# Modulated differential attention block followed by a routed expert feed-forward

A Trainium2 kernel in raw Bass, and a series of changes to it. Each change is traced through the code, then its result is given.

The kernel runs 16 attention groups of four sub-heads through a software pipeline in which each engine has its own program and hand-written semaphores order everything. For each group Sync loads split queries and keys, Tensor computes max tiles and score units, Vector reduces and splits the maxima, Scalar takes exponentials, and Pool applies the causal mask. Tensor then multiplies by the values into bank 6, Scalar copies the result to `OTS`, Tensor transposes it into bank 7, and `normalise` on Vector writes one of two halves of `U1`. `head_difference` on Pool adds the two maps of each head into `U`, and `s_u1` and `s_u` count these last two steps. After the groups, Tensor applies the low-pass matrix to `U`, and normalisation, the output projection and the expert layers follow.

## The inputs

The reference program's inputs, by name, type and shape:

~~~text
L0_attn_query: float32 [2, 512, 256]
L0_attn_Wq: float32 [256, 256]
L0_attn_Wk: float32 [256, 256]
L0_attn_Wv: float32 [256, 256]
L0_attn_Wout: float32 [256, 256]
L0_attn_lambda_q1: float32 [8]
L0_attn_lambda_k1: float32 [8]
L0_attn_lambda_q2: float32 [8]
L0_attn_lambda_k2: float32 [8]
L0_attn_rms_weight: float32 [16]
L0_ffn_gate_weight: float32 [8, 256]
L0_ffn_w_gate: float32 [8, 176, 256]
L0_ffn_w_up: float32 [8, 176, 256]
L0_ffn_w_down: float32 [8, 256, 176]
L0_ffn_sw_gate: float32 [352, 256]
L0_ffn_sw_up: float32 [352, 256]
L0_ffn_sw_down: float32 [256, 352]
L0_c: float32 [2, 256]
L0_wmod: float32 [256, 1536]
~~~

## The kernel

This version passes the check below. Parts that the changes do not touch are left out, as marked.

~~~python
from contextlib import ExitStack
import math
import numpy as np
import concourse.bass as bass
from concourse import mybir
F32 = mybir.dt.float32
BF16 = mybir.dt.bfloat16
U32 = mybir.dt.uint32
ALU = mybir.AluOpType
ACT = mybir.ActivationFunctionType
AX = mybir.AxisListType
P = 128
B, T, E = 2, 512, 256
H = 16
D = E // H // 2
NT = T // P
KC = E // P
SUBS = 2 * H
GS = 4
NG = B * SUBS // GS
GB = NG // B
NX, F = 8, 176
FS = 2 * F
ROUTED = NX * F // P
NF = -(-(NX * F + FS) // P)
PARTS = 3
STACK = PARTS * PARTS * D
ROWS = STACK + PARTS
VW = 32
LAMBDA_INIT = 0.8 - 0.6 * math.exp(-0.3 * 12)
EPS = 1e-5
QUARTER = 1 / math.sqrt(2 * D)
ROOT_MAX = 2.0 ** 64 * (1 - 2.0 ** -24)
MEAN_MAX = 2.0 ** 124 * (1 - 2.0 ** -23)
UNITS = GS + 1
MASKS = 2 * GS + 1
ITEMS = NT * GS + 1
SENDS = (PARTS, PARTS * PARTS)
RING = 4
SEG = {0: (0, 512), 1: (512, 384), 3: (896, 128)}
class Group:
    def __init__(self, off, base=None):
        self.static = base is None
        self.slot, self.par = off % RING, off % 2
        self.n = off if base is None else base * RING + off
        self.round = off // RING if base is None else base + off // RING
    def valid(self):
        return not self.static or 0 <= self.n < NG
def wait(engine, sem, value):
    if isinstance(value, int) and value <= 0:
        return
    engine.wait_ge(sem, value)
def item_number(g, k):
    if g.static and g.n == 0:
        return k if k < 4 else k - 1
    return g.n * ITEMS - 1 + k
def transpose_number(g):
    if g.static and g.n == NG - 1:
        return NG * ITEMS - 1
    return (g.n + 1) * ITEMS - 1 + 4
def item_bank(g, k):
    if g.static and g.n == 0:
        return (k if k < 4 else k - 1) % 2
    return (g.par + k + 1) % 2
def attention_block(nc, x, c_t, w_mod, w_qkv, w_out, rms_w, lam, w_router, w_gate, w_up, w_down,
                    rope, low_pass, causal, ident, ident_b, picks, out):
    q_stack = nc.dram_tensor("q_parts", (B, KC, PARTS, D, H, T), BF16, kind="Internal").ap()
    k_stack = nc.dram_tensor("k_parts", (B, KC, PARTS, PARTS, D, H, T), BF16, kind="Internal").ap()
    with ExitStack() as ctx:
        def sb(name, shape, dt=F32):
            return ctx.enter_context(nc.sbuf_tensor(name, shape, dt))
        def sem(name):
            return ctx.enter_context(nc.semaphore(name))
        X = sb("X", [P, B * NT, E])
        XN = sb("XN", [P, B * NT, E])
        HT = sb("HT", [P, B, KC, T])
        WQKV = sb("WQKV", [P, KC, 5 * E])
        WO = sb("WO", [P, KC, E])
        WOS = sb("WOS", [P, KC, E])
        WG = sb("WG", [P, KC, NF * P])
        WU = sb("WU", [P, KC, NF * P])
        WD = sb("WD", [P, NF, E])
        LP = sb("LP", [P, NT, T])
        CAUSAL = sb("CAUSAL", [P, T])
        ID = sb("ID", [P, P])
        IDB = sb("IDB", [P, P], BF16)
        PICK = sb("PICK", [PARTS * NX, ROUTED * P], BF16)
        V = sb("V", [P, NG, NT, VW])
        U = sb("U", [P, NG, NT, 2 * 2 * D])
        VS = sb("VS", [P, 2, NT, 2, VW])
        OTS = sb("OTS", [P, 2, T])
        U1 = sb("U1", [P, 2, NT * GS, 2 * D])
        RZ = sb("RZ", [P, NT * 2, 2])
        JUNK = sb("JUNK", [P, T])
        JUNKM = sb("JUNKM", [P, 2, T], BF16)
        MX = sb("MX", [P, 2, GS * NT])
        MR = sb("MR", [P, 2, GS * NT])
        NM = sb("NM", [P, 2, PARTS, GS * NT], BF16)
        NMT = sb("NMT", [PARTS * GS * NT, 2, P], BF16)
        GAB = sb("GAB", [P, B, 2, E])
        MOD = sb("MOD", [P, 4, KC, B])
        STAT = sb("STAT", [P, B * NT, 6])
        MV = sb("MV", [P, B * NT, 2])
        RSTD = sb("RSTD", [P, B * NT])
        CT = sb("CT", [P, KC, B])
        SC = sb("SC", [P, KC, B])
        LAM = sb("LAM", [P, 4, D])
        LV = sb("LV", [P, 8])
        RMSW = sb("RMSW", [P, KC])
        WR = sb("WR", [P, KC, NX])
        IOTA = sb("IOTA", [P, NX])
        MHALF = sb("MHALF", [P, NT * H])
        MS = sb("MS", [P, B * NT, H])
        MSF = sb("MSF", [P, B * NT, H])
        CWT = sb("CWT", [PARTS * NX, B, T], BF16)
        ROUTE = sb("ROUTE", [P, 10, B * NT, NX])
        RIDX = sb("RIDX", [P, B * NT, NX], U32)
        CWP = sb("CWP", [P, B * NT, PARTS, NX], BF16)
        R1 = sb("R1", [P, 2 * UNITS * 1024])
        WMOD = R1[:, 0:3072].rearrange("p (k n) -> p k n", k=KC)
        ROPE = R1[:, 3072:5120].rearrange("p (a t) -> p a t", a=4)
        TMP = R1[:, 5120:8192].rearrange("p (r a t) -> p r a t", r=2, a=3)
        PRT = R1[:, 8192:9728].bitcast(BF16).rearrange("p (r a t) -> p r a t", r=2, a=PARTS)
        PT = R1[:, :].rearrange("p (r u n) -> p r u n", r=2, u=UNITS)
        R2 = sb("R2", [P, 8192])
        QS = R2[:, 0:4096].bitcast(BF16).rearrange("p (r s t) -> p r s t", r=RING, s=GS)
        KS = R2[:, 4096:8192].bitcast(BF16).rearrange("p (r s t) -> p r s t", r=RING, s=GS)
        FEAT = [R[:, 0:NF * T].rearrange("p (c t) -> p c t", c=NF) for R in (R1, R2)]
        AT2 = U[:, :, :, :].rearrange("p g b n -> p (g b n)")
        SQ = R1[:, 0:2048].rearrange("p (i n) -> p i n", n=E)
        CL = R1[:, 2048:4096].rearrange("p (i n) -> p i n", n=E)
        AN = XN
        AT = R2[:, 0:B * KC * T].rearrange("p (b k t) -> p b k t", b=B, k=KC)
        MT = U[:, :, :, :].rearrange("p g b n -> p (g b n)").rearrange("p (a t) -> p a t", a=4)
        PS = ctx.enter_context(nc.psum_tensor("PS", [P, 8, 512], F32))
        UNIT = [PS[:, 0:2, :].rearrange("p a n -> p (a n)"), PS[:, 2:4, :].rearrange("p a n -> p (a n)")]
# ... lines 137 to 172 left out
        s_pve = sem("pv_copied")
        s_ot = sem("output_transposed")
        s_rz = sem("norm_chain")
        s_u1 = sem("normalised_heads")
        s_u = sem("head_difference")
        s_lp = sem("low_pass_ready")
        s_cl = sem("low_pass_clamped")
# ... lines 180 to 206 left out
        def load_group(sp, g):
            wait(sp, s_unit, (g.n - RING + 1) * UNITS)
            half = g.round % 2 if g.static else None
            qv = q_stack.rearrange("b m p d s t -> (b m) (p d) s t")
# ... lines 211 to 219 left out
        def send_max(sp, g):
            wait(sp, s_itf, transpose_number(g) + 1)
            n = GS * NT
            for p in range(PARTS):
                sp.dma_start(QS[STACK + p:STACK + p + 1, g.slot].rearrange("o s (b t) -> o (s b) t", t=P),
                             NMT[p * n:(p + 1) * n, g.par, :]).then_inc(s_nmx[g.slot], 16)
        @block.sync
        def _(sp):
            sp.dma_start(X[:, :, :], x.rearrange("b (n p) e -> p (b n) e", p=P)).then_inc(s_x, 16)
            sp.dma_start(WQKV[:, :, :], w_qkv).then_inc(s_wqkv, 16)
            sp.dma_start(ROPE, rope).then_inc(s_rope, 16)
            sp.dma_start(CAUSAL[:, :], causal).then_inc(s_att, 16)
            sp.dma_start(LP[:, :, :], low_pass).then_inc(s_att, 16)
            sp.dma_start(WO[:, :, :], w_out).then_inc(s_att, 16)
            sp.dma_start(WG[:, :, :], w_gate).then_inc(s_moe, 16)
            sp.dma_start(WU[:, :, :], w_up).then_inc(s_moe, 16)
            sp.dma_start(WD[:, :, :], w_down).then_inc(s_moe, 16)
            for n in range(4 * B):
                b, m, side = n // 4, n // 2 % 2, n % 2
                for p in range(PARTS):
                    if p == 0:
                        sp.wait_ge(s_cut, 2 * n + 1)
                    elif p == 1:
                        sp.wait_ge(s_cut, 2 * n + 2)
                    else:
                        sp.wait_ge(s_res, 2 * n + 2)
                    src = PRT[:, n % 2, p, :]
                    if side == 0:
                        sp.dma_start(q_stack[b, m, p].rearrange("d s t -> (d s) t"), src).then_inc(s_stk[side], 16)
                    else:
                        for r in range(PARTS):
                            sp.dma_start(k_stack[b, m, p, r].rearrange("d s t -> (d s) t"),
                                         src).then_inc(s_stk[side], 16)
            for side in range(2):
                sp.wait_ge(s_stk[side], 16 * SENDS[side] * 2 * B)
            sp.wait_ge(s_ones, 1)
            for g in range(RING):
                load_group(sp, Group(g))
            send_max(sp, Group(0))
            send_max(sp, Group(1))
            with sp.Fori(0, (NG - RING) // RING) as i:
                for u in range(RING):
                    load_group(sp, Group(u + RING, i))
                    send_max(sp, Group(u + 2, i))
            send_max(sp, Group(NG - 2))
            send_max(sp, Group(NG - 1))
            for i in range(B * NT):
                sp.wait_ge(s_fo, i + 1)
                sp.dma_start(out.rearrange("b (n p) e -> p (b n) e", p=P)[:, i, :], X[:, i, :]).then_inc(s_out, 16)
            sp.wait_ge(s_out, 16 * B * NT)
        def act_step(act, g):
            prev = Group(0)
            if g.valid():
                for u in range(UNITS):
                    act.wait_ge(s_unit, g.n * UNITS + u + 1)
                    if u == 0:
                        wait(act, s_pv, g.n - 1)
                    nc.scalar.activation(PT[:, g.par, u, :], UNIT[(g.par + u) % 2], ACT.Exp).then_inc(s_exp, 1)
        def act_copy_values(act, g):
            act.wait_ge(s_pv, g.n + 1)
            wait(act, s_ot, g.n - 1)
            nc.scalar.copy(OTS[:, g.par, :], PS[:, 6, :]).then_inc(s_pve, 1)
        @block.scalar
        def _(act):
            act.dma_start(CT[:, :, :], c_t).then_inc(s_cst, 16)
            act.dma_start(WMOD, w_mod).then_inc(s_cst, 16)
            act.dma_start(ID[:, :], ident).then_inc(s_misc, 16)
            act.dma_start(IDB[:, :], ident_b).then_inc(s_misc, 16)
            act.dma_start(PICK[:, :], picks).then_inc(s_misc, 16)
            act.dma_start(LAM[:, :, :], lam.rearrange("p (a d) -> p a d", a=4)).then_inc(s_misc, 16)
            act.dma_start(RMSW[:, :], rms_w).then_inc(s_misc, 16)
            act.dma_start(WR[:, :, :], w_router).then_inc(s_misc, 16)
            act.wait_ge(s_cst, 32)
            nc.scalar.activation(SC[:, :, :], CT[:, :, :], ACT.Tanh, scale=0.5).then_inc(s_tanhc, 1)
            for b in range(B):
                act.wait_ge(s_modp, 2 + b)
                nc.scalar.copy(GAB[:, b].rearrange("p a n -> p (a n)"), PS[:, 5 + b, :]).then_inc(s_modv, 1)
            act.wait_ge(s_dot, 2)
            nc.scalar.activation(LV[:, 2:4], LV[:, 0:2], ACT.Exp).then_inc(s_lam, 1)
            for n in range(4 * B):
                act.wait_ge(s_rx, n + 1)
                if n >= 2:
                    act.wait_ge(s_stk[n % 2], 16 * SENDS[n % 2] * (n // 2))
                nc.scalar.copy(PRT[:, n % 2, 0, :], TMP[:, n % 2, 0, :]).then_inc(s_cut, 1)
                act.wait_ge(s_res, 2 * n + 1)
                nc.scalar.copy(PRT[:, n % 2, 1, :], TMP[:, n % 2, 1, :]).then_inc(s_cut, 1)
            for n in range(B * NT // 2):
                b = n // 2
                act.wait_ge(s_vp, n + 1)
                for j in range(2):
                    nc.scalar.copy(V[:, b * GB:(b + 1) * GB, n % 2 * 2 + j, 0:VW],
                                   PS[:, n, j * E:(j + 1) * E].rearrange("p (g w) -> p g w", w=VW)
                                   ).then_inc(s_vr, 1)
            act_step(act, Group(0))
            act_step(act, Group(1))
            act_copy_values(act, Group(0))
            with act.Fori(0, 3) as i:
                for u in range(RING):
                    act_step(act, Group(u + 2, i))
                    act_copy_values(act, Group(u + 1, i))
            for n in (14, 15):
                act_step(act, Group(n))
                act_copy_values(act, Group(n - 1))
            act_copy_values(act, Group(NG - 1))
            for n in range(B * NT):
                act.wait_ge(s_cl, n + 1)
                nc.scalar.activation(SQ[:, n, :], CL[:, n, :], ACT.Square, scale=QUARTER).then_inc(s_sq, 1)
            for n in range(B * KC):
                act.wait_ge(s_at, n + 1)
                nc.scalar.copy(AT[:, n // KC, n % KC, :], PS[:, 4 + n, :]).then_inc(s_atc, 1)
            act.wait_ge(s_le, 1)
            nc.scalar.activation(ROUTE[:, 1], ROUTE[:, 0], ACT.Exp).then_inc(s_lx, 1)
            for b in range(B):
                act.wait_ge(s_cwt, b + 1)
                nc.scalar.copy(CWT[:, b, :], PS[0:PARTS * NX, 6 + b, 0:T // 2].bitcast(BF16)).then_inc(s_cwc, 1)
            for n in range(B * NF):
                act.wait_ge(s_gu, n + 1)
                if n >= 2:
                    act.wait_ge(s_guf, n - 1)
                nc.scalar.activation(MT[:, n % 2, :], PS[:, n % 2 * 3, :], ACT.Tanh, scale=0.5).then_inc(s_th, 1)
        def inverse_root(pool, count, v):
            pool.wait_ge(s_pin, count)
            nc.gpsimd.tensor_tensor(v, v, MHALF[:, 0:v.shape[1]], ALU.pow).then_inc(s_pow, 1)
        def stage_values(pool, g):
            wait(pool, s_pv, g.n - 1)
            nc.gpsimd.tensor_copy(VS[:, g.par, :, :, 0:2 * D],
                                  V[:, bass.ds(g.n, 1), :, :].rearrange("p o b (h d) -> p (o b) h d", h=2)
                                  ).then_inc(s_vs, 1)
        def mask_group(pool, g):
            for u in range(GS):
                pool.wait_ge(s_exp, g.n * UNITS + u + 1)
                a = PT[:, g.par, u, :].rearrange("p (a n) -> p a n", a=2)[:, :, 0:P]
                pool.sem_inc(s_seen, 1)
                for v, pat in ((a, [[0, 2], [1, P]]), (PT[:, g.par, u, 896:1024], [[1, P]])):
                    nc.gpsimd.affine_select(out=v, in_=v, pattern=pat, compare_op=ALU.is_ge, fill=0.0,
                                            base=0, channel_multiplier=-1).then_inc(s_msk, 1)
            pool.wait_ge(s_exp, g.n * UNITS + UNITS)
            pool.sem_inc(s_seen, 1)
            v = PT[:, g.par, GS, :].rearrange("p (a n) -> p a n", a=GS)[:, :, 0:P]
            nc.gpsimd.affine_select(out=v, in_=v, pattern=[[0, GS], [1, P]], compare_op=ALU.is_ge, fill=0.0,
                                    base=0, channel_multiplier=-1).then_inc(s_msk, 1)
        def head_difference(pool, g):
            pool.wait_ge(s_u1, g.n + 1)
            v = U1[:, g.par].rearrange("p (b i) d -> p b i d", i=2)
            nc.gpsimd.tensor_tensor(U[:, bass.ds(g.n, 1), :, :].rearrange("p o b (h d) -> p (o b h) d", h=2),
                                    v[:, :, 0, :], v[:, :, 1, :], ALU.add).then_inc(s_u, 1)
        @block.gpsimd
        def _(pool):
            nc.gpsimd.memset(VS[:, :, :, :, :], 0.0).then_inc(s_vinit, 1)
            nc.gpsimd.memset(MHALF[:, :], -0.5).then_inc(s_u, 1)
            pool.wait_ge(s_u, 1)
            pool.wait_ge(s_vinit, 1)
            nc.gpsimd.memset(VS[:, :, :, :, 2 * D:2 * D + 1], 1.0).then_inc(s_vinit, 1)
            pool.wait_ge(s_vinit, 2)
            nc.gpsimd.memset(KS[64:96, :, :, :], 1.0).then_inc(s_ones, 1)
            pool.wait_ge(s_ones, 1)
            nc.gpsimd.iota(IOTA[:, :], pattern=[[1, NX]], base=0, channel_multiplier=0,
                           allow_small_or_imprecise_dtypes=True).then_inc(s_ones, 1)
            inverse_root(pool, 1, RSTD[:, :])
            for n in range(4 * B):
                r = n % 2
                pool.wait_ge(s_cut, 2 * n + 1)
                nc.gpsimd.tensor_tensor(TMP[:, r, 1, :], TMP[:, r, 0, :], PRT[:, r, 0, :],
                                        ALU.subtract).then_inc(s_res, 1)
                pool.wait_ge(s_cut, 2 * n + 2)
                pool.wait_ge(s_res, 2 * n + 1)
                nc.gpsimd.tensor_tensor(PRT[:, r, 2, :], TMP[:, r, 1, :], PRT[:, r, 1, :],
                                        ALU.subtract).then_inc(s_res, 1)
            pool.wait_ge(s_modv, B)
            g = GAB[:, :, :, :].rearrange("p b a n -> p (b a n)")
            up = AT2[:, 0:2 * B * E]
            low = AT2[:, 2 * B * E:4 * B * E]
            nc.gpsimd.tensor_scalar(up, g, 0.0, None, ALU.is_ge).then_inc(s_gate, 1)
            nc.gpsimd.tensor_scalar(low, g, 0.25, None, ALU.max).then_inc(s_gate, 1)
            pool.wait_ge(s_gate, 2)
            nc.gpsimd.tensor_tensor(low, low, up, ALU.mult).then_inc(s_gate, 1)
            nc.gpsimd.tensor_scalar(g, g, -0.25, None, ALU.min).then_inc(s_gate, 1)
            nc.gpsimd.tensor_scalar(up, up, -1.0, 1.0, ALU.mult, ALU.add).then_inc(s_gate, 1)
            pool.wait_ge(s_gate, 5)
            nc.gpsimd.tensor_tensor(g, g, up, ALU.mult).then_inc(s_gate, 1)
            pool.wait_ge(s_gate, 6)
            nc.gpsimd.tensor_tensor(g, g, low, ALU.add).then_inc(s_gate, 1)
            pool.wait_ge(s_gate, 7)
            pool.wait_ge(s_vr, B * NT)
            pool.wait_ge(s_vinit, 2)
            for n in range(2):
                stage_values(pool, Group(n))
                mask_group(pool, Group(n))
            with pool.Fori(0, 3) as i:
                for u in range(RING):
                    stage_values(pool, Group(u + 2, i))
                    mask_group(pool, Group(u + 2, i))
                    head_difference(pool, Group(u, i))
            for n in (14, 15):
                stage_values(pool, Group(n))
                mask_group(pool, Group(n))
                head_difference(pool, Group(n - 2))
            head_difference(pool, Group(14))
            head_difference(pool, Group(15))
            for b in range(B):
                inverse_root(pool, 2 + b, MS[:, b * NT:(b + 1) * NT, :].rearrange("p n h -> p (n h)"))
            inverse_root(pool, 4, RSTD[:, :])
        def max_tile(dve, g, k):
# ... lines 423 to 431 left out
            dve.sem_inc(s_seen, 1)
            nc.vector.tensor_tensor_reduce(out=JUNKM[:, item_bank(g, k), 0:w], in0=bank[:, 0:w], in1=CAUSAL[:, T - w:T], scale=1.0,
                                           scalar=-3.0e38, op0=ALU.add, op1=ALU.max,
                                           accum_out=MX[:, g.par, j:j + 1]).then_inc(s_itf, 1)
        def copy_max(dve, g, n, bank):
            q = (g.par + 1) % 2
            if g.static:
                h = g.n - 3
                if h >= 0:
                    dve.wait_ge(s_nmx[h % RING], 48 * (h // RING + 1))
            else:
                dve.wait_ge(s_nmx[(g.slot + 1) % RING], g.round * 48 if g.slot < 3 else g.round * 48 + 48)
            nc.vector.tensor_copy(NMT[:, q, :], bank[0:PARTS * GS * NT, 0:P // 2].bitcast(BF16)).then_inc(s_itf, 1)
        def split_max(dve, g):
            last = item_number(g, ITEMS - 1)
            dve.wait_ge(s_itf, last + 1)
            nm = NM[:, g.par]
            nc.vector.tensor_scalar(nm[:, 0, :], MX[:, g.par], -1.0, None, ALU.mult).then_inc(s_mxc, 1)
            dve.wait_ge(s_mxc, g.n * 3 + 1)
            nc.vector.scalar_tensor_tensor(out=MR[:, g.par], in0=MX[:, g.par], scalar=-1.0, in1=nm[:, 0, :],
                                           op0=ALU.mult, op1=ALU.subtract).then_inc(s_mxc, 1)
            dve.wait_ge(s_mxc, g.n * 3 + 2)
            nc.vector.tensor_copy(nm[:, 1, :], MR[:, g.par]).then_inc(s_mxc, 1)
            dve.wait_ge(s_mxc, g.n * 3 + 3)
            nc.vector.tensor_tensor(nm[:, 2, :], MR[:, g.par], nm[:, 1, :], ALU.subtract).then_inc(s_split, 1)
        def normalise(dve, g):
            dve.wait_ge(s_ot, g.n + 1)
            o = PS[:, 7, :].rearrange("p (b w) -> p b w", w=VW)
            rz = RZ[:, :, :].rearrange("p b i -> p (b i)")
            nc.vector.reciprocal(rz, o[:, :, 2 * D]).then_inc(s_rz, 1)
            dve.wait_ge(s_rz, g.n * 2 + 1)
            nc.vector.tensor_scalar(RZ[:, :, 1], RZ[:, :, 1], LV[:, 5:6], None, ALU.mult).then_inc(s_rz, 1)
            dve.wait_ge(s_rz, g.n * 2 + 2)
            wait(dve, s_u, g.n)
            nc.vector.tensor_tensor(U1[:, g.par], o[:, :, 0:2 * D],
                                    rz.unsqueeze(2).to_broadcast([P, NT * GS, 2 * D]), ALU.mult).then_inc(s_u1, 1)
        def dve_step(dve, g_max, g_norm):
            for k in range(ITEMS):
                if g_max.valid():
                    max_tile(dve, g_max, k)
                if k == 8 and g_norm.valid():
                    normalise(dve, g_norm)
            if g_max.valid():
                split_max(dve, g_max)
        @block.vector
        def _(dve):
            chain, powers = [0], [0]
            def link(ins):
                chain[0] += 1
                ins.then_inc(s_dv, 1)
                dve.wait_ge(s_dv, chain[0])
            def layer_norm():
                for n in range(B * NT):
                    last = nc.vector.bn_stats(STAT[:, n, :], X[:, n, :])
                link(last)
                for n in range(B * NT):
                    last = nc.vector.bn_aggr(MV[:, n, :], STAT[:, n, :])
                link(last)
                nc.vector.tensor_scalar(RSTD[:, :], MV[:, :, 1], EPS, None, ALU.add).then_inc(s_pin, 1)
                powers[0] += 1
                dve.wait_ge(s_pow, powers[0])
                for n in range(B * NT):
                    nc.vector.tensor_scalar(XN[:, n, :], X[:, n, :], MV[:, n, 0:1], RSTD[:, n:n + 1],
                                            ALU.subtract, ALU.mult).then_inc(s_ln, 1)
            def modulate(first_count, which):
                for n in range(B * KC):
                    b, k = n // KC, n % KC
                    dve.wait_ge(s_tr, first_count + n + 1)
                    nc.vector.tensor_scalar(HT[:, b, k, :], PS[:, (4 if which else 0) + n, :],
                                            MOD[:, 2 * which + 1, k, b:b + 1], MOD[:, 2 * which, k, b:b + 1],
                                            ALU.mult, ALU.add).then_inc(s_ht, 1)
            dve.wait_ge(s_tanhc, 1)
            link(nc.vector.scalar_tensor_tensor(out=SC[:, :, :], in0=SC[:, :, :], scalar=1.0, in1=CT[:, :, :],
                                                op0=ALU.add, op1=ALU.mult))
            nc.vector.tensor_scalar(SC[:, :, :], SC[:, :, :], 0.5, None, ALU.mult).then_inc(s_sc, 1)
            dve.wait_ge(s_misc, 96)
            for i in range(2):
                nc.vector.tensor_tensor_reduce(out=JUNK[:, 16 * i:16 * i + D], in0=LAM[:, 2 * i, :],
                                               in1=LAM[:, 2 * i + 1, :], scale=1.0, scalar=0.0, op0=ALU.mult,
                                               op1=ALU.add, accum_out=LV[:, i:i + 1]).then_inc(s_dot, 1)
            dve.wait_ge(s_x, 16)
            layer_norm()
            dve.wait_ge(s_lam, 1)
            link(nc.vector.tensor_tensor(LV[:, 4:5], LV[:, 3:4], LV[:, 2:3], ALU.subtract))
            link(nc.vector.tensor_scalar(LV[:, 5:6], LV[:, 4:5], -LAMBDA_INIT, None, ALU.add))
            dve.wait_ge(s_modp, 1)
            link(nc.vector.tensor_copy(MOD[:, :, :, :], PS[:, 7, 0:4 * KC * B].rearrange(
                "p (a k b) -> p a k b", a=4, k=KC)))
            for a in (1, 3):
                last = nc.vector.tensor_scalar(MOD[:, a], MOD[:, a], 1.0, None, ALU.add)
            link(last)
            modulate(0, 0)
            dve.wait_ge(s_att, 48)
            for k in range(KC):
                nc.vector.tensor_scalar(WOS[:, k, :], WO[:, k, :], RMSW[:, k:k + 1], 1.0 - LAMBDA_INIT,
                                        ALU.mult, ALU.mult)
            dve.wait_ge(s_rope, 16)
            for n in range(4 * B):
                r, side = n % 2, n % 2
                dve.wait_ge(s_proj, n + 1)
                if n >= 2:
                    dve.wait_ge(s_res, 2 * n - 2)
# ... lines 534 to 543 left out
            with dve.Fori(0, 3) as i:
                for u in range(RING):
                    dve_step(dve, Group(u + 4, i), Group(u, i))
            dve.wait_ge(s_it, NG * ITEMS)
            copy_max(dve, Group(NG), None, PS[:, 4 + (NG * ITEMS - 1) % 2, :])
            for n in range(12, 16):
                normalise(dve, Group(n))
# ... lines 551 to 584 left out
            R = [ROUTE[:, i] for i in range(10)]
            lg = PS[:, 0, 0:B * NT * NX].rearrange("p (n e) -> p n e", e=NX)
            def wide(a):
                return a.to_broadcast([P, B * NT, NX])
# ... lines 589 to 635 left out
        def pe_max_tile(pe, g, k):
            n, bank = item_number(g, k), 4 + item_bank(g, k)
            if k == 4:
                if g.static and g.n == 0:
                    return
                pe.wait_ge(s_split, g.n)
                wait(pe, s_itf, n - 1)
                pe.sem_inc(s_seen, 1)
                pe_transpose_max(pe, (g.par + 1) % 2, bank)
                return
            if k == 0:
                pe.wait_ge(s_ld[g.slot], (g.round + 1) * 64)
            wait(pe, s_itf, n - 1)
            j = k if k < 4 else k - 1
            s, tb = j // NT, j % NT
# ... lines 651 to 653 left out
        def pe_transpose_max(pe, par, bank):
            nc.tensor.transpose(PS[0:PARTS * GS * NT, bank, 0:P // 2].bitcast(BF16),
                                NM[:, par].rearrange("p a n -> p (a n)"), IDB[:, :]).then_inc(s_it, 1)
        def pe_unit(pe, g, u):
            if u == 0:
                pe.wait_ge(s_nmx[g.slot], (g.round + 1) * 48)
            wait(pe, s_exp, g.n * UNITS + u - 1)
            o = UNIT[(g.par + u) % 2]
            if u < GS:
                for j, (at, w) in SEG.items():
                    last = nc.tensor.matmul(o[:, at:at + w], KS[0:ROWS, g.slot, u, j * P:(j + 1) * P],
                                            QS[0:ROWS, g.slot, u, T - w:T], start=True, stop=True)
            else:
                for s in range(GS):
                    last = nc.tensor.matmul(o[:, 2 * P * s:2 * P * (s + 1)], KS[0:ROWS, g.slot, s, 2 * P:3 * P],
                                            QS[0:ROWS, g.slot, s, 2 * P:T], start=True, stop=True)
            last.then_inc(s_unit, 1)
        def pe_values(pe, g, j):
            if j == 0:
                pe.wait_ge(s_msk, (g.n + 1) * MASKS)
                pe.wait_ge(s_vs, g.n + 1)
                wait(pe, s_pve, g.n)
            for s in range(GS):
                if j == 2:
                    src = PT[:, g.par, GS, 2 * P * s:2 * P * (s + 1)]
                else:
                    at, w = SEG[j]
                    src = PT[:, g.par, s, at:at + w]
                last = nc.tensor.matmul(PS[VW * s:VW * (s + 1), 6, j * P:T], VS[:, g.par, j, s // 2, :], src,
                                        start=(j == 0), stop=(j == 2), skip_group_check=True)
            if j == 2:
                last.then_inc(s_pv, 1)
        def pe_transpose_values(pe, g):
            pe.wait_ge(s_pve, g.n + 1)
            wait(pe, s_u1, g.n)
            for tb in range(NT):
                last = nc.tensor.transpose(PS[:, 7, tb * P:(tb + 1) * P], OTS[:, g.par, tb * P:(tb + 1) * P], ID[:, :])
            last.then_inc(s_ot, 1)
        def pe_step(pe, g_max, g_unit, g_val, g_tr):
            k = 0
            for u in range(UNITS):
                if g_unit.valid():
                    pe_unit(pe, g_unit, u)
                for _ in range(4 if u < 2 else 3):
                    if g_max.valid():
                        pe_max_tile(pe, g_max, k)
                    k += 1
                if g_val.valid() and u < NT:
                    pe_values(pe, g_val, (0, 1, 3, 2)[u])
                if g_tr.valid() and u == 1:
                    pe_transpose_values(pe, g_tr)
        @block.tensor
        def _(pe):
            pe.wait_ge(s_sc, 1)
            for a, which in enumerate((0, 1, 3, 4)):
                for m in range(KC):
                    at = (a * KC + m) * B
                    for k in range(KC):
                        last = nc.tensor.matmul(PS[:, 7, at:at + B], WMOD[:, k, which * E + m * P:which * E + (m + 1) * P],
                                                SC[:, k, :], start=(k == 0), stop=(k == KC - 1))
            last.then_inc(s_modp, 1)
            for b in range(B):
                for k in range(KC):
                    last = nc.tensor.matmul(PS[:, 5 + b, :], SC[:, k, b:b + 1].to_broadcast([P, P]),
                                            WMOD[:, k, :].rearrange("p (a n) -> p a n", a=2)[:, :, 2 * E:3 * E],
                                            start=(k == 0), stop=(k == KC - 1))
                last.then_inc(s_modp, 1)
            def transposes(src, bank, b, k, count):
                for tb in range(NT):
                    last = nc.tensor.transpose(PS[:, bank, tb * P:(tb + 1) * P],
                                               src[:, b * NT + tb, k * P:(k + 1) * P], ID[:, :])
                last.then_inc(count, 1)
# ... lines 726 to 740 left out
                        last = nc.tensor.matmul(PS[:, 4 + 2 * (n % 2) + i, :], WQKV[:, k, at:at + P], HT[:, b, k, :],
                                                start=(k == 0), stop=(k == KC - 1))
                last.then_inc(s_proj, 1)
            for n in range(B * NT // 2):
                for j in range(2):
                    for k in range(KC):
                        tb = n % 2 * 2 + j
                        last = nc.tensor.matmul(PS[:, n, j * E:(j + 1) * E], HT[:, n // 2, k, tb * P:(tb + 1) * P],
                                                WQKV[:, k, 4 * E:5 * E], start=(k == 0), stop=(k == KC - 1))
                last.then_inc(s_vp, 1)
            pe.wait_ge(s_rot, 4 * B)
            pe.wait_ge(s_ones, 1)
            none = Group(-1)
            for g in range(2):
                for k in range(ITEMS):
                    pe_max_tile(pe, Group(g), k)
            pe.wait_ge(s_vr, B * NT)
            pe_step(pe, Group(2), Group(0), none, none)
            pe_step(pe, Group(3), Group(1), Group(0), none)
            with pe.Fori(0, 3) as i:
                for u in range(RING):
                    pe_step(pe, Group(u + 4, i), Group(u + 2, i), Group(u + 1, i), Group(u, i))
            last = NG * ITEMS - 1
            pe.wait_ge(s_split, NG)
            pe.wait_ge(s_itf, last - 1)
            pe_transpose_max(pe, (NG - 1) % 2, 4 + last % 2)
            pe_step(pe, none, Group(14), Group(13), Group(12))
            pe_step(pe, none, Group(15), Group(14), Group(13))
            pe_step(pe, none, none, Group(15), Group(14))
            pe_transpose_values(pe, Group(15))
            pe.wait_ge(s_u, NG + 1)
            pe.wait_ge(s_exp, NG * UNITS)
            pe.wait_ge(s_att, 48)
            for n in range(B * NT):
                b, tb = n // NT, n % NT
                for k in range(NT):
                    last = nc.tensor.matmul(PS[:, n // 2, n % 2 * E:(n % 2 + 1) * E], LP[:, k, tb * P:(tb + 1) * P],
                                            U[:, b * GB:(b + 1) * GB, k, :], start=(k == 0), stop=(k == NT - 1))
                last.then_inc(s_lp, 1)
            pe.wait_ge(s_u1, NG)
            pe.wait_ge(s_itf, NG * ITEMS)
            for n in range(B * KC):
                if n % KC == 0:
                    pe.wait_ge(s_an, (n // KC + 1) * NT)
                transposes(AN, 4 + n, n // KC, n % KC, s_at)
            for n in range(B * NT):
                b, tb = n // NT, n % NT
                pe.wait_ge(s_atc, (b + 1) * KC)
                for k in range(KC):
                    last = nc.tensor.matmul(PS[:, n // 2, n % 2 * E:(n % 2 + 1) * E], AT[:, b, k, tb * P:(tb + 1) * P],
                                            WOS[:, k, :], start=(k == 0), stop=(k == KC - 1))
                last.then_inc(s_op, 1)
            for n in range(B * KC):
                if n % KC == 0:
                    pe.wait_ge(s_ln, B * NT + (n // KC + 1) * NT)
                transposes(XN, 4 + n, n // KC, n % KC, s_tr)
            pe.wait_ge(s_ht, 2 * B * KC)
            for n in range(B * NT):
                b, tb = n // NT, n % NT
                for k in range(KC):
                    last = nc.tensor.matmul(PS[:, 0, n * NX:(n + 1) * NX], HT[:, b, k, tb * P:(tb + 1) * P],
                                            WR[:, k, :], start=(k == 0), stop=(k == KC - 1))
            last.then_inc(s_lg, 1)
            pe.wait_ge(s_cwp, 1)
            for b in range(B):
                for tb in range(NT):
                    last = nc.tensor.transpose(PS[0:PARTS * NX, 6 + b, tb * P // 2:(tb + 1) * P // 2].bitcast(BF16),
                                               CWP[:, b * NT + tb].rearrange("p a e -> p (a e)"), IDB[:, :])
                last.then_inc(s_cwt, 1)
            pe.wait_ge(s_cwc, B)
# ... lines 811 to 850 left out
def kernel(**inputs):
# ... lines 852 to 860 left out
    def experts(w, sw):
        w = np.concatenate([np.transpose(w, (2, 0, 1)).reshape(E, NX * F), sw.T], axis=1)
        return np.pad(w, ((0, 0), (0, NF * P - w.shape[1])))
    down = np.concatenate([np.transpose(a["ffn_w_down"], (0, 2, 1)).reshape(NX * F, E), a["ffn_sw_down"].T])
    lam = np.concatenate([a["attn_lambda_" + k] for k in ("q1", "k1", "q2", "k2")])
    arrays = {
        "x": a["attn_query"], "c_t": a["c"].T, "w_mod": a["wmod"],
        "w_qkv": np.concatenate([wq[:, order], wq[:, twin], wk[:, order], wk[:, twin], a["attn_Wv"]], axis=1),
        "w_out": a["attn_Wout"], "rms_w": np.tile(a["attn_rms_weight"], H), "lam": np.tile(lam[None, :], (P, 1)),
# ... lines 870 to 881 left out
    for name, v in arrays.items():
        v = np.ascontiguousarray(v)
        feed["in_" + name] = v
        args.append(nc.dram_tensor("in_" + name, v.shape, mybir.dt.from_np(v.dtype), kind="ExternalInput").ap())
    args.append(nc.dram_tensor("out", (B, T, E), F32, kind="ExternalOutput").ap())
# ... lines 887 to 890 left out
~~~

## The check

Each version is built for the chip and then run in the instruction-level simulator with its race detector on. The run must end, and the outputs must be finite and agree with the reference within bounds. A version can fail by a data race (a PSUM bank conflict among them), a semaphore race, a deadlock, NaN or inf, wrong values, a read of memory that it has not written, or a refusal by the build. The simulator fills memory that was never written with NaN and refuses most reads of bytes that still belong to an earlier tile.

## Change 1, to the kernel above

~~~diff
--- before.py
+++ after.py
@@ -462,7 +462,7 @@
             dve.wait_ge(s_rz, g.n * 2 + 1)
             nc.vector.tensor_scalar(RZ[:, :, 1], RZ[:, :, 1], LV[:, 5:6], None, ALU.mult).then_inc(s_rz, 1)
             dve.wait_ge(s_rz, g.n * 2 + 2)
-            wait(dve, s_u, g.n)
+            dve.wait_ge(s_u, g.n + 1)
             nc.vector.tensor_tensor(U1[:, g.par], o[:, :, 0:2 * D],
                                     rz.unsqueeze(2).to_broadcast([P, NT * GS, 2 * D]), ALU.mult).then_inc(s_u1, 1)
         def dve_step(dve, g_max, g_norm):
~~~

The change makes `normalise` wait unconditionally for `s_u` to reach `g.n + 1`, where it waited for `g.n` through a helper that skips a plain integer of zero or less. Two things are to be checked: whether Pool can always finish `head_difference` of the preceding group without needing the `normalise` that now waits for it, and whether the `s_u` count covers the last reader of the `U1` half that `normalise` overwrites.

`s_u` gets 1 from the `MHALF` memset and 1 from each `head_difference`, so `dve.wait_ge(s_u, g.n + 1)` asks for differences 0 to g-1; group 0 needs the memset alone. Pool runs the masks of g+1 before difference g-1. `normalise` has already waited for `s_ot` at g+1, and Tensor issues those transposes at u == 1, behind `pe_values` of g+1, which waits for `s_msk` at (g+2)*9. The masks are therefore done. Only `pool.wait_ge(s_u1, g.n + 1)` remains, and for difference g-1 it needs `normalise` through g-1, which is earlier on Vector. Before group 15, Pool goes from difference 13 straight to 14, which needs `normalise` of 14. No circle forms.

`U1[:, g.par]` has two halves, so the half written for g was last read by difference g-2. A count of g+1 includes that group and one more. Each difference's increment is attached to the reading instruction itself, so the read is finished before the write starts.

Verdict: it passes the check.

Result: the version passed the check.

## Change 2, to the kernel above

~~~diff
--- before.py
+++ after.py
@@ -277,7 +277,7 @@
                     nc.scalar.activation(PT[:, g.par, u, :], UNIT[(g.par + u) % 2], ACT.Exp).then_inc(s_exp, 1)
         def act_copy_values(act, g):
             act.wait_ge(s_pv, g.n + 1)
-            wait(act, s_ot, g.n - 1)
+            wait(act, s_ot, g.n)
             nc.scalar.copy(OTS[:, g.par, :], PS[:, 6, :]).then_inc(s_pve, 1)
         @block.scalar
         def _(act):
@@ -359,15 +359,15 @@
             nc.gpsimd.affine_select(out=v, in_=v, pattern=[[0, GS], [1, P]], compare_op=ALU.is_ge, fill=0.0,
                                     base=0, channel_multiplier=-1).then_inc(s_msk, 1)
         def head_difference(pool, g):
-            pool.wait_ge(s_u1, g.n + 1)
+            pool.wait_ge(s_u1, g.n + 2)
             v = U1[:, g.par].rearrange("p (b i) d -> p b i d", i=2)
             nc.gpsimd.tensor_tensor(U[:, bass.ds(g.n, 1), :, :].rearrange("p o b (h d) -> p (o b h) d", h=2),
                                     v[:, :, 0, :], v[:, :, 1, :], ALU.add).then_inc(s_u, 1)
         @block.gpsimd
         def _(pool):
             nc.gpsimd.memset(VS[:, :, :, :, :], 0.0).then_inc(s_vinit, 1)
-            nc.gpsimd.memset(MHALF[:, :], -0.5).then_inc(s_u, 1)
-            pool.wait_ge(s_u, 1)
+            nc.gpsimd.memset(MHALF[:, :], -0.5).then_inc(s_u, 2)
+            pool.wait_ge(s_u, 2)
             pool.wait_ge(s_vinit, 1)
             nc.gpsimd.memset(VS[:, :, :, :, 2 * D:2 * D + 1], 1.0).then_inc(s_vinit, 1)
             pool.wait_ge(s_vinit, 2)
@@ -500,6 +500,7 @@
                     nc.vector.tensor_scalar(HT[:, b, k, :], PS[:, (4 if which else 0) + n, :],
                                             MOD[:, 2 * which + 1, k, b:b + 1], MOD[:, 2 * which, k, b:b + 1],
                                             ALU.mult, ALU.add).then_inc(s_ht, 1)
+            nc.vector.memset(JUNKM[:, 0, 0:1], 0.0).then_inc(s_u1, 1)
             dve.wait_ge(s_tanhc, 1)
             link(nc.vector.scalar_tensor_tensor(out=SC[:, :, :], in0=SC[:, :, :], scalar=1.0, in1=CT[:, :, :],
                                                 op0=ALU.add, op1=ALU.mult))
@@ -685,7 +686,7 @@
                 last.then_inc(s_pv, 1)
         def pe_transpose_values(pe, g):
             pe.wait_ge(s_pve, g.n + 1)
-            wait(pe, s_u1, g.n)
+            pe.wait_ge(s_u1, g.n + 1)
             for tb in range(NT):
                 last = nc.tensor.transpose(PS[:, 7, tb * P:(tb + 1) * P], OTS[:, g.par, tb * P:(tb + 1) * P], ID[:, :])
             last.then_inc(s_ot, 1)
@@ -768,7 +769,7 @@
             pe_step(pe, none, Group(15), Group(14), Group(13))
             pe_step(pe, none, none, Group(15), Group(14))
             pe_transpose_values(pe, Group(15))
-            pe.wait_ge(s_u, NG + 1)
+            pe.wait_ge(s_u, NG + 2)
             pe.wait_ge(s_exp, NG * UNITS)
             pe.wait_ge(s_att, 48)
             for n in range(B * NT):
@@ -777,7 +778,7 @@
                     last = nc.tensor.matmul(PS[:, n // 2, n % 2 * E:(n % 2 + 1) * E], LP[:, k, tb * P:(tb + 1) * P],
                                             U[:, b * GB:(b + 1) * GB, k, :], start=(k == 0), stop=(k == NT - 1))
                 last.then_inc(s_lp, 1)
-            pe.wait_ge(s_u1, NG)
+            pe.wait_ge(s_u1, NG + 1)
             pe.wait_ge(s_itf, NG * ITEMS)
             for n in range(B * KC):
                 if n % KC == 0:
~~~

The change gives `s_u` an initial count of 2 and `s_u1` one from a new memset, raises several waits on both, and asks `act_copy_values` for one more `s_ot`. Two things are to be checked: whether `wait(dve, s_u, g.n)` in `normalise` still covers `head_difference` of group `g.n - 2` reading the same `U1` half, and whether the `s_ot` count is reachable before each `OTS` copy.

The `MHALF` memset puts `s_u` at 2 and each `head_difference` adds 1. `wait(dve, s_u, g.n)` therefore passes with differences 0 to g-3 done, while the half `U1[:, g.par]` is read by difference g-2. Up to group 14 another path covers that read: the transposes of g stand behind `pe_values` of g+1, which waits for masks that Pool runs after difference g-2.

Group 15 has no successor. Of Pool's work, its transposes follow nothing later than the masks of 15, and Pool runs the difference of group 13 after those masks. `normalise` of 15 waits for `s_u` at 15, which is 2 plus the 13 differences of groups 0 to 12. Vector may overwrite half 1 while Pool still reads it for group 13.

`act_copy_values` of g also waits for `s_pv` at g+1. Tensor issues the matmul that gives it at u == 3, after the transposes of g-1 at u == 1, and matmuls complete in order. `s_ot` at g is reachable, so only the `U1` overlap remains.

Verdict: it fails with a data race.

Result: the version failed with a data race.

~~~text
RaceCondition: Single-core race (core 0)
WRITE(U1) without proper synchronization with prior op READ(U1) which is Pool instruction #208, but this WRITE is only synchronized with Pool instructions through #207.
Prior Instruction I-1007 :  PL TensorTensor wait:S[normalised_heads]>=15 out=[dt.float32@U_set+1664:[[2048, 128], [1, 128]]] in=[dt.float32@U1_set+256:[[512, 128], [32, 8], [1, 16]], dt.float32@U1_set+272:[[512, 128], [32, 8], [1, 16]]] op=AluOpType.add  update:S[head_difference]++1
Current Instruction I-1873 : DVE TensorTensor wait:S[head_difference]>=15 out=[dt.float32@U1_set+256:[[512, 128], [1, 256]]] in=[dt.float32@PS_set+3584:[[4096, 128], [32, 16], [1, 16]], dt.float32@RZ_set:[[16, 128], [1, 16], [0, 16]]] op=AluOpType.mult  update:S[normalised_heads]++1
~~~

## Change 3, on top of change 1

~~~diff
--- before.py
+++ after.py
@@ -277,7 +277,7 @@
                     nc.scalar.activation(PT[:, g.par, u, :], UNIT[(g.par + u) % 2], ACT.Exp).then_inc(s_exp, 1)
         def act_copy_values(act, g):
             act.wait_ge(s_pv, g.n + 1)
-            wait(act, s_ot, g.n - 1)
+            wait(act, s_ot, g.n)
             nc.scalar.copy(OTS[:, g.par, :], PS[:, 6, :]).then_inc(s_pve, 1)
         @block.scalar
         def _(act):
@@ -359,15 +359,15 @@
             nc.gpsimd.affine_select(out=v, in_=v, pattern=[[0, GS], [1, P]], compare_op=ALU.is_ge, fill=0.0,
                                     base=0, channel_multiplier=-1).then_inc(s_msk, 1)
         def head_difference(pool, g):
-            pool.wait_ge(s_u1, g.n + 1)
+            pool.wait_ge(s_u1, g.n + 2)
             v = U1[:, g.par].rearrange("p (b i) d -> p b i d", i=2)
             nc.gpsimd.tensor_tensor(U[:, bass.ds(g.n, 1), :, :].rearrange("p o b (h d) -> p (o b h) d", h=2),
                                     v[:, :, 0, :], v[:, :, 1, :], ALU.add).then_inc(s_u, 1)
         @block.gpsimd
         def _(pool):
             nc.gpsimd.memset(VS[:, :, :, :, :], 0.0).then_inc(s_vinit, 1)
-            nc.gpsimd.memset(MHALF[:, :], -0.5).then_inc(s_u, 1)
-            pool.wait_ge(s_u, 1)
+            nc.gpsimd.memset(MHALF[:, :], -0.5).then_inc(s_u, 2)
+            pool.wait_ge(s_u, 2)
             pool.wait_ge(s_vinit, 1)
             nc.gpsimd.memset(VS[:, :, :, :, 2 * D:2 * D + 1], 1.0).then_inc(s_vinit, 1)
             pool.wait_ge(s_vinit, 2)
@@ -500,6 +500,7 @@
                     nc.vector.tensor_scalar(HT[:, b, k, :], PS[:, (4 if which else 0) + n, :],
                                             MOD[:, 2 * which + 1, k, b:b + 1], MOD[:, 2 * which, k, b:b + 1],
                                             ALU.mult, ALU.add).then_inc(s_ht, 1)
+            nc.vector.memset(JUNKM[:, 0, 0:1], 0.0).then_inc(s_u1, 1)
             dve.wait_ge(s_tanhc, 1)
             link(nc.vector.scalar_tensor_tensor(out=SC[:, :, :], in0=SC[:, :, :], scalar=1.0, in1=CT[:, :, :],
                                                 op0=ALU.add, op1=ALU.mult))
@@ -685,7 +686,7 @@
                 last.then_inc(s_pv, 1)
         def pe_transpose_values(pe, g):
             pe.wait_ge(s_pve, g.n + 1)
-            wait(pe, s_u1, g.n)
+            pe.wait_ge(s_u1, g.n + 1)
             for tb in range(NT):
                 last = nc.tensor.transpose(PS[:, 7, tb * P:(tb + 1) * P], OTS[:, g.par, tb * P:(tb + 1) * P], ID[:, :])
             last.then_inc(s_ot, 1)
@@ -768,7 +769,7 @@
             pe_step(pe, none, Group(15), Group(14), Group(13))
             pe_step(pe, none, none, Group(15), Group(14))
             pe_transpose_values(pe, Group(15))
-            pe.wait_ge(s_u, NG + 1)
+            pe.wait_ge(s_u, NG + 2)
             pe.wait_ge(s_exp, NG * UNITS)
             pe.wait_ge(s_att, 48)
             for n in range(B * NT):
~~~

The change starts `s_u` at 2 and `s_u1` at 1, raises most waits on them by one, and has `act_copy_values` wait for one more `s_ot`. Two things are to be checked: whether `normalise`, waiting for `g.n + 1`, follows the last `head_difference` that reads its `U1` half, and whether Tensor's late `s_u` and `s_u1` waits together order `normalise`'s bank 7 reads before the `AN` transposes.

`s_u` starts at 2 from the `MHALF` memset, so a wait for `g.n + 1` asks for differences 0 to g-2. `U1` has two halves, and the half written for g was last read by difference g-2, the last one counted. `s_u1` starts at 1 from the `JUNKM` memset, first on Vector's FIFO queue, so `pool.wait_ge(s_u1, g.n + 2)` means `normalise` of 0 to g.

Tensor waits for `s_u` at `NG + 2`, 18, which is all 16 differences. Difference 15 had waited for `s_u1` at 17, so `normalise` of 15 has finished with bank 7. `pe.wait_ge(s_u1, NG)` counts only 15 calls, but it stands behind the `s_u` wait in the same program, and the `AN` transposes into banks 4 to 7 follow both.

Within the groups, `pe.wait_ge(s_u1, g.n + 1)` counts `normalise` through g-1. The added `s_ot` is reachable: the transposes of g-1 at u == 1 precede the matmul at u == 3 that brings `s_pv` to g+1.

Verdict: it passes the check.

Result: the version passed the check.

## Change 4, to the kernel above

~~~diff
--- before.py
+++ after.py
@@ -359,7 +359,7 @@
             nc.gpsimd.affine_select(out=v, in_=v, pattern=[[0, GS], [1, P]], compare_op=ALU.is_ge, fill=0.0,
                                     base=0, channel_multiplier=-1).then_inc(s_msk, 1)
         def head_difference(pool, g):
-            pool.wait_ge(s_u1, g.n + 1)
+            pool.wait_ge(s_u1, g.n + 2)
             v = U1[:, g.par].rearrange("p (b i) d -> p b i d", i=2)
             nc.gpsimd.tensor_tensor(U[:, bass.ds(g.n, 1), :, :].rearrange("p o b (h d) -> p (o b h) d", h=2),
                                     v[:, :, 0, :], v[:, :, 1, :], ALU.add).then_inc(s_u, 1)
~~~

The change raises the `s_u1` wait in `head_difference` from `g.n + 1` to `g.n + 2`. Two things are to be checked: whether each `normalise` that Pool now waits for can run before the `s_u` increment held back behind that wait, and whether `s_u1` receives enough increments for every group's `head_difference` to pass, the last included.

`s_u1` starts at 0, so difference g now waits for `normalise` of 0 to g+1. `s_u` starts at 1, and `normalise` of g+1 waits for it at g+1, which is differences 0 to g-1, all earlier on Pool. The call also needs the transposes of g+1, which Tensor issues behind `pe_values` of g+2, and Pool runs the masks of g+2 before difference g. For g = 14 they stand behind `pe_values` of 15, and Pool runs the masks of 15 before difference 13. Through group 14 each awaited `normalise` can run while Pool holds the next `s_u` increment back.

The printed increments of `s_u1` are those in `normalise`: twelve calls in `dve.Fori(0, 3)` and four in `range(12, 16)`, 16 in all. Difference 15 waits for 17, and no group 16 exists to supply it.

Pool stops there, and `s_u` stays at 1 plus 15, which is 16. Tensor stands at `pe.wait_ge(s_u, NG + 1)`, which needs 17, so no low-pass matmul is issued and `s_lp` gets no increment. Pool waits for a call that is never made, Tensor waits for Pool, and the kernel cannot end.

Verdict: it deadlocks.

Result: the version deadlocked.

~~~text
DeadlockException: Deadlock detected!
simulate(): machine quiescent with 33 timeline(s) still parked — deadlock:
  core 0 I-1011: parked on SemWait { wait: SyncWait { sync_type: semaphore, id: 146, ant_name: Some("normalised_heads"), wait_mode: sem_ge_imm, wait_value: Some(17), wait_reg: None }, receive_overhead_ns: 35 }
  core 0 I-1013: parked on DeviceAcquire { device: Engine { engine: Pool, component: WAIT_STAGE }, role: OTHER, parts: DeviceParts { mask: 65535, mode: 0 } }
  core 0 I-1015: parked on DeviceAcquire { device: Engine { engine: Pool, component: WAIT_STAGE }, role: OTHER, parts: DeviceParts { mask: 65535, mode: 0 } }
  core 0 I-1017: parked on DeviceAcquire { device: Engine { engine: Pool, component: WAIT_STAGE }, role: OTHER, parts: DeviceParts { mask: 65535, mode: 0 } }
[cut]
~~~

## Change 5, on top of change 3

~~~diff
--- before.py
+++ after.py
@@ -769,7 +769,7 @@
             pe_step(pe, none, Group(15), Group(14), Group(13))
             pe_step(pe, none, none, Group(15), Group(14))
             pe_transpose_values(pe, Group(15))
-            pe.wait_ge(s_u, NG + 2)
+            pe.wait_ge(s_u, NG + 1)
             pe.wait_ge(s_exp, NG * UNITS)
             pe.wait_ge(s_att, 48)
             for n in range(B * NT):
@@ -778,7 +778,7 @@
                     last = nc.tensor.matmul(PS[:, n // 2, n % 2 * E:(n % 2 + 1) * E], LP[:, k, tb * P:(tb + 1) * P],
                                             U[:, b * GB:(b + 1) * GB, k, :], start=(k == 0), stop=(k == NT - 1))
                 last.then_inc(s_lp, 1)
-            pe.wait_ge(s_u1, NG)
+            pe.wait_ge(s_u1, NG + 1)
             pe.wait_ge(s_itf, NG * ITEMS)
             for n in range(B * KC):
                 if n % KC == 0:
~~~

The change lowers Tensor's `s_u` wait before the low-pass matmuls from `NG + 2` to `NG + 1` and raises its later `s_u1` wait from `NG` to `NG + 1`. Two things are to be checked: whether every `head_difference` write to `U` is complete before the `LP` matmuls read it, and whether all `normalise` reads of bank 7 are complete before the `AN` transposes write there.

`s_u` is 2 from the `MHALF` memset plus 1 per difference, so `pe.wait_ge(s_u, NG + 1)` passes at 17 with 15 differences done, groups 0 to 14. Difference 15 is Pool's last and waits for `s_u1` at 17, behind `normalise` of 15; it writes group 15 of `U`. The matmuls read `U[:, b * GB:(b + 1) * GB, k, :]` with `GB` 8. Tiles n = 0 to 3 read groups 0 to 7, which are complete. Tile n = 4 is the first with b = 1 and reads groups 8 to 15. The two waits between the `s_u` wait and the matmuls, `s_exp` at 80 and `s_att` at 48, count exponentials and loads of constants, not Pool's difference. Tensor may read group 15 before or while Pool writes it.

`pe.wait_ge(s_u1, NG + 1)` asks for 17, the `JUNKM` memset plus 16 `normalise` calls, and each increment sits on the call's last bank 7 read. The `AN` transposes follow, so that place holds. The wait stands behind the `LP` matmuls, however, and orders nothing for their reads of `U`.

Verdict: it fails with a data race.

Result: the version failed with a data race.

~~~text
RaceCondition: Single-core race (core 0)
READ(U) without proper synchronization with prior op WRITE(U) which is Pool instruction #210, but this READ is only synchronized with Pool instructions through #209.
Prior Instruction I-1011 :  PL TensorTensor wait:S[normalised_heads]>=17 out=[dt.float32@U_set+1920:[[2048, 128], [1, 128]]] in=[dt.float32@U1_set+256:[[512, 128], [32, 8], [1, 16]], dt.float32@U1_set+272:[[512, 128], [32, 8], [1, 16]]] op=AluOpType.add  update:S[head_difference]++1
Current Instruction I-3257 :  PE Matmult out=[dt.float32@PS_set+1024:[[4096, 128], [1, 256]]] in=[dt.float32@U_set+1024:[[2048, 128], [128, 8], [1, 32]], dt.float32@LP_set:[[2048, 128], [1, 128]]] start_tensor_calc=True stop_tensor_calc=False tile_size=(128, 128) tile_position=(0, 0) 
~~~
